# A change to a kernel

A Trainium2 kernel in raw Bass. Each change is traced through the code before it is run; then its result is given, and at the end why.

## The inputs

The reference program's inputs, by name, type and shape:

~~~text
x: float32 [4, 256, 128]
ctx_1024: float32 [4, 256, 128]
L0_attn_Wq: float32 [128, 128]
L0_attn_Wk: float32 [128, 128]
L0_attn_Wv: float32 [128, 128]
L0_attn_Wo: float32 [128, 128]
L0_xattn_W_kv: float32 [128, 256]
L0_xattn_W_q: float32 [128, 128]
L0_xattn_W_proj: float32 [128, 128]
L0_xattn_b_proj: float32 [128]
L0_ffn_gate_w: float32 [128, 8]
L0_ffn_w1: float32 [8, 128, 512]
L0_ffn_b1: float32 [8, 512]
L0_ffn_w2: float32 [8, 512, 128]
L0_ffn_b2: float32 [8, 128]
~~~

## The kernel

This version passes the check below. Parts that the changes do not touch are left out, as marked.

~~~python
from contextlib import ExitStack
import concourse.bass as bass
from concourse import mybir
ALU = mybir.AluOpType
ACT = mybir.ActivationFunctionType
AX_X = mybir.AxisListType.X
F32 = mybir.dt.float32
BF16 = mybir.dt.bfloat16
U32 = mybir.dt.uint32
NB, S, D = 4, 256, 128
P = 128
NT = S // P
NH, HD = 16, 8
NG, GH = 4, 4
NE, TOPK, FF = 8, 2, 512
NC = FF // P
NPART = 3
BLOCK = NPART * HD
ROWS = NPART * BLOCK
NFILL = NPART * NPART
MAXROW = ROWS
VW = 32
VC = HD + 1
NPAIR = NG // 2
SCALE = float(HD) ** -0.5
EPS = 1e-5
NHID = 4
NA = 3
UP_EARLY = 8
WARM = 16
MASKED = -2.0 ** 100
LARGEST = 2.0 ** 126
FFN_STEPS = ((-11, "u0"), (-10, "u1"), (-9, "u2"), (-8, "u3"), (-4, "u4"), (-3, "u5"), (-1, "u6"), (1, "u7 g0"),
             (2, "d0 g1 g2"), (3, "d1 d2 g3"), (4, "d3 g4 g5"), (5, "d4 s0 g6 g7"), (7, "u8 d5"), (8, "d6 u9 d7 d8"),
             (9, "s1 u10 d9 u11 d10 d11 s2"), (10, "u12 u13 d12 u14 d13 u15 d14 d15 s3"))
LAG = 11
NJOB = 2 * NB
GRP_UNITS = (3, 4)
def plan():
    extra, row_of = {}, {}
    def put(half, *step):
        extra.setdefault(half, []).append(step)
    start = [("keep_warm", 0, 0), ("ln_stats", 0, 0), ("constants", 0, 0), ("ln_apply", 0, 0), ("ln_turn", 0, 0),
             ("ln_stats", 0, 1), ("constants", 0, 1), ("ln_apply", 0, 1), ("qk_self", 0, 0), ("ln_turn", 0, 1),
             ("ctx_turn", 1, 0), ("ctx_turn", 1, 1), ("qk_cast", 0, 0), ("ln_stats", 0, 2), ("qk_self", 0, 1),
             ("ln_apply", 0, 2), ("ln_stats", 0, 3), ("stack_fill", 0, 0)]
    start += [("q_select", 0, 0, g, u) for g in range(2) for u in range(2)]
    start += [("ln_turn", 0, 2)]
    start += [("q_select", 0, 0, g, u) for g in range(2, NG) for u in range(2)]
    start += [("stack_put", 0, 1), ("stack_fill", 0, 1)]
    put(1, "v_self", 0, 0)
    put(2, "qk_self", 0, 2)
    put(2, "stack_get", 0, 1)
    put(3, "rope", 0, 2)
    put(3, "k_cross", 1, 0)
    put(4, "ln_apply", 0, 3)
# ... lines 57 to 70 left out
    put(9, "ctx_turn", 1, 3)
    put(10, "v_cross", 1, 2)
    put(12, "k_cross", 1, 3)
    put(13, "v_cross", 1, 3)
    put(13, "stack_write", 0, 3, 1)
    put(14, "stack_write", 0, 3, 0)
    put(16, "stack_read", 0, 3, 1)
    put(16, "stack_read", 0, 3, 0)
    for b in range(NB):
        put(16 + 3 * b, "k_split", 1, b)
        put(17 + 3 * b, "stack_write_k", 1, b)
    for b in range(1, NB):
        put(8 * b + 1, "v_self", 0, b)
# ... lines 84 to 104 left out
    last = 2 * NG * NJOB + LAG
    for half, names in FFN_STEPS:
# ... lines 107 to 115 left out
    for half in range(last + 24):
        units = []
        for kind, m in (("scores_max", half), ("scores_exp", half - LAG)):
# ... lines 119 to 122 left out
        if half in row_of:
            order.append(("max_rows", *row_of[half]))
        order += [step for _, step in sorted(units, key=lambda unit: unit[0])]
        if half in row_of:
# ... lines 127 to 133 left out
    count, total, steps = [0, 0], 0, []
# ... lines 135 to 143 left out
        st = dict(kind=kind, s=s, b=b, g=g[0] if g else 0, u=g[1] if len(g) > 1 else 0, misc=misc, unit=0,
                  norm=norms.get(kind, 0))
# ... lines 146 to 154 left out
def heads_of(g):
    k, j = divmod(g, 2)
    return [k * 2 * GH + 2 * i + j for i in range(GH)]
def unit_of(s, g, u):
    heads = heads_of(g)
    if s == 0 and u == 0:
        return heads, 0
    if s == 0:
        return heads[2 * (u - 1):2 * u], 1
    return heads[2 * (u % 2):2 * (u % 2) + 2], u // 2
def a_units_until(job):
    return sum(NG * GRP_UNITS[j // NB] for j in range(job + 1))
def b_units_until(group):
    return sum(GRP_UNITS[n // (NG * NB)] for n in range(group + 1))
def build(nc, x, ctx_in, w_self, w_cross, b_proj, rope, gate_w, w1_biases, w2, out):
    steps, a_total, b_total = plan()
    use = {(st["kind"], st["s"], st["b"]): st["misc"] for st in steps if st["misc"]}
    scratch = nc.dram_tensor("scratch", [2, NB, 2, NPART, P, S], BF16).ap()
    with ExitStack() as ctx:
        def sb(name, shape, dt=F32):
            return ctx.enter_context(nc.sbuf_tensor(name, shape, dt))
        def sem(name):
            return ctx.enter_context(nc.semaphore(name))
        def sems(name, n=NB):
            return [sem(f"{name}{i}") for i in range(n)]
        res = sb("res", [P, NB, NT, D])
# ... lines 181 to 184 left out
        gate_sb = sb("gate_sb", [P, NE])
        rope_sb = sb("rope_sb", [P, 2, S])
        bproj = sb("bproj", [P, D])
        ident = sb("ident", [P, P])
        ident16 = sb("ident16", [P, P], BF16)
        mask16 = sb("mask16", [P, GH, P], BF16)
        row_mask = sb("row_mask", [P, S])
        masked = sb("masked", [P, 2, 2 * S], BF16)
        mask16T = sb("mask16T", [P, GH, P], BF16)
        ones = sb("ones", [P, P])
        neg_half = sb("neg_half", [P, NT])
        euler = sb("euler", [P, NE])
        stats = sb("stats", [P, NB, NT, 6])
        mv = sb("mv", [P, NB, NT, 2])
        rstd = sb("rstd", [P, NB, NT])
# ... lines 200 to 202 left out
        rot = sb("rot", [P, 2, 2, 2, S])
        kc = sb("kc", [P, NB, S])
        hid = sb("hid", [P, NHID, NC, S])
        parts = hid[:, 0:3].rearrange("p n c t -> p (n c t)").bitcast(BF16).rearrange(
            "p (b w i t) -> p b w i t", b=NB, w=2, i=NPART)
        parts_ctx = sb("parts_ctx", [P, NB, NPART, S], BF16)
        stackQ = sb("stackQ", [MAXROW + 2, NB, NH, S], BF16)
        stackK = sb("stackK", [MAXROW + 2, NB, NH, S], BF16)
        ones16 = sb("ones16", [P, S], BF16)
        V = sb("V", [P, 2, NB, NT, NH // 2, 3 * VC])
        def values_in(s, b):
            both = V[:, s, b].rearrange("p t m c -> p (t m) c")
            whole = both[:, :, 0:HD]
            return bass.AP(whole.tensor, whole.offset, [whole.ap[0], whole.ap[1], [2 * VC, 2], [1, HD]])
        negmax = sb("negmax", [P, NB, NH, NT])
        maxT = sb("maxT", [NT * NH, NB, 2, P], BF16)
        E = sb("E", [P, 3, GH, NT, S])
        one_hot = E[:, 2].rearrange("p h t s -> p (h t s)").bitcast(BF16)[:, 0:NH * 5 * BLOCK].rearrange(
# ... lines 221 to 229 left out
        NW = 6
        w1s = sb("w1s", [P, NW, FF + NC])
        w2s = sb("w2s", [P, NW, NC, D])
        psA = ctx.enter_context(nc.psum_tensor("psA", [P, NA, 512], F32))
        psB = ctx.enter_context(nc.psum_tensor("psB", [P, 2, 512], F32))
        psV = ctx.enter_context(nc.psum_tensor("psV", [P, 512], F32))
        psM = ctx.enter_context(nc.psum_tensor("psM", [P, 2, 512], F32))
        def own_q(b):
            return 0 if b == 0 else 16
        def own_k(b):
            return 16 * NFILL if b < 2 else 16 * NPART
        def select_bank(pair):
            return (psA[:, 0], psA[:, 1], psA[:, 2], psA[:, 0], psB[:, 0], psB[:, 1], psA[:, 1], psA[:, 2])[pair]
        def up_bank(q):
            if q < UP_EARLY:
                return psA[:, q % 2]
            return (psA[:, 0], psA[:, 1], psB[:, 0], psB[:, 1])[(q - UP_EARLY) % 4]
        def sum_bank(b):
            return psA[:, 2] if b % 2 == 0 else psV
        x_in, ctx_loaded = sems("x_in"), sem("ctx_loaded")
        wQK_in, wVO_in, wC_in, rope_in = sem("wQK_in"), sem("wVO_in"), sem("wC_in"), sem("rope_in")
        gate_in, bproj_in = sem("gate_in"), sem("bproj_in")
        ident_set, row_mask_set, consts, v_init, v_zeroed = sem("ident_set"), sem("row_mask_set"), sem("consts"), sem("v_init"), sem("v_zeroed")
        ones16_set, ones_in = sem("ones16_set"), sem("ones_in")
        misc_full, misc_taken = sems("misc_full", 2), sems("misc_taken", 2)
        var_ready, rstd_ready, xn_ready = sem("var_ready"), sem("rstd_ready"), sem("xn_ready")
        parts_k_self, parts_q_self = sems("parts_k_self"), sems("parts_q_self")
        scr_k_self, scr_q_self = sems("scr_k_self"), sems("scr_q_self")
        parts_k, parts_q, scr_k = sems("parts_k"), sems("parts_q"), sems("scr_k")
        rope_first, qk_full = sem("rope_first"), sem("qk_full")
        first_sum, first_rest = sem("first_sum"), sem("first_rest")
        one_hot_zeroed, one_hot_set = sem("one_hot_zeroed"), sem("one_hot_set")
        q_selected, q_copied = sem("q_selected"), sem("q_copied")
        q_in, k_in, maxrow_in = sems("q_in"), sems("k_in"), sems("maxrow_in")
        a_full, a_taken = sem("a_full"), sem("a_taken")
# ... lines 265 to 275 left out
        def thrice(s, b, i, n):
            src = scratch[s, b, 0, i:i + n]
            return bass.AP(src.tensor, src.offset, [[NH * S, n * HD], [0, NPART], [1, NH * S]])
        block = ctx.enter_context(nc.Block())
        @block.sync
        def _(sp):
# ... lines 282 to 291 left out
            sp.dma_start(bproj[:, :], b_proj.partition_broadcast(P)).then_inc(bproj_in, 16)
            def write_parts(s, b, which, src, done):
                sp.dma_start(scratch[s, b, which].rearrange("i p t -> p i t"), src).then_inc(done, 16)
            def read_q(s, b):
                sp.dma_start(stackQ[0:ROWS, b], thrice(s, b, 0, NPART)).then_inc(q_in[b], 16)
            def fill_k(b, i, r, ready):
                sp.wait_ge(ready, r + 1)
                sp.dma_start(stackK[i * BLOCK + r:(i + 1) * BLOCK:NPART, b], parts[:, b, 1, r]).then_inc(k_in[b], 16)
            def fill_q(b, i, r, ready):
                sp.wait_ge(ready, i + 1)
                sp.dma_start(stackQ[i * BLOCK + r:(i + 1) * BLOCK:NPART, b], parts[:, b, 0, i]).then_inc(q_in[b], 16)
            def read_k(s, b):
                src = scratch[s, b, 1]
                by_part = bass.AP(src.tensor, src.offset, [[NH * S, HD], [P * S, NPART], [1, NH * S]])
                for i in range(NPART):
                    r = i * NPART * HD
                    sp.dma_start(stackK[r:r + NPART * HD, b], by_part).then_inc(k_in[b], 16)
            sp.wait_ge(ones16_set, 1)
            for i in range(2):
                half = ones16[i * P // 2:(i + 1) * P // 2, :]
                sp.dma_start(stackK[MAXROW + i:MAXROW + i + 1].rearrange("o b h t -> o (b h) t"),
                             half).then_inc(ones_in, 16)
            for st in steps:
                kind, s, b = st["kind"], st["s"], st["b"]
                if kind == "stack_fill" and s == 0:
                    for r in range(NPART):
                        for i in range(NPART if b > 0 or r == 0 else NPART - 1):
                            fill_k(b, i, r, parts_k_self[b])
                if kind == "stack_fill" and s == 1:
                    for i in range(NPART):
                        for r in range(NPART):
                            fill_q(b, i, r, parts_q[b])
                if kind == "stack_write":
                    which = st["g"]
                    sp.wait_ge((parts_q_self[b], parts_k_self[b])[which], NPART)
                    write_parts(s, b, which, parts[:, b, which], (scr_q_self[b], scr_k_self[b])[which])
                if kind == "stack_read":
                    which = st["g"]
                    sp.wait_ge((scr_q_self[b], scr_k_self[b])[which], 16)
                    if which == 1:
# ... lines 332 to 338 left out
                    sp.wait_ge(b_full, b_units_until(NG * (b + 1) - 1))
                    sp.wait_ge(scr_k[b], 16)
                    read_k(s, b)
                if kind == "max_rows":
                    bank, k = use[("max_turn", s, b)][0]
                    sp.wait_ge(misc_taken[bank], k)
                    for i in range(2):
                        sp.dma_start(stackQ[MAXROW + i:MAXROW + i + 1, b].rearrange("o h (t q) -> o (h t) q", t=NT),
                                     maxT[:, b, i, :]).then_inc(maxrow_in[b], 16)
                if kind == "route_pick":
                    sp.wait_ge(chosen, b + 1)
                    chosen_e = [sp.value_load(top_i[0:1, b, k:k + 1], min_val=0, max_val=NE - 1) for k in range(TOPK)]
                    for k, e in enumerate(chosen_e):
                        n = b * TOPK + k
                        if n >= NW:
# ... lines 354 to 370 left out
        def _(pool):
            own = [0]
            def then(ins):
                own[0] += 1
                ins.then_inc(pool_own, 1)
                pool.wait_ge(pool_own, own[0])
            def split(src, dst, ready):
                pool.tensor_copy(dst[:, 0], src).then_inc(ready, 1)
                pool.wait_ge(ready, 1)
                then(pool.tensor_tensor(src, src, dst[:, 0], ALU.subtract))
                pool.tensor_copy(dst[:, 1], src).then_inc(ready, 1)
                pool.wait_ge(ready, 2)
                pool.tensor_tensor(dst[:, 2], src, dst[:, 1], ALU.subtract).then_inc(ready, 1)
            def causal(m, sign):
                pool.affine_select(out=m[:, :, :], in_=m[:, :, :], compare_op=ALU.is_ge, fill=MASKED, base=0,
                                   pattern=[[0, GH], [-sign, P]], channel_multiplier=sign).then_inc(consts, 1)
            then(pool.memset(neg_half[:, :], -0.5))
            then(pool.memset(ident[:, :], 0.0))
            pool.affine_select(out=ident[:, :], in_=ident[:, :], compare_op=ALU.not_equal, fill=1.0, base=0,
                               pattern=[[-1, P]], channel_multiplier=1).then_inc(ident_set, 1)
            pool.memset(ones16[:, :], 1.0).then_inc(ones16_set, 1)
            v_pairs = V[:, :, :, :, :, :].rearrange("p w b t m c -> p (w b t m) c")
            pool.memset(v_pairs[:, :, HD:VC], 1.0).then_inc(v_init, 1)
            pool.memset(v_pairs[:, :, 3 * VC - 1:3 * VC], 1.0).then_inc(v_init, 1)
            pool.memset(ones[:, :], 1.0).then_inc(consts, 1)
            pool.memset(euler[:, :], 2.718281828459045).then_inc(consts, 1)
            pool.memset(ident16[:, :], 0.0)
            then(pool.memset(row_mask[:, :], 0.0))
            then(pool.memset(mask16[:, :, :], 0.0))
            def rsqrt_var(n, b):
                pool.wait_ge(var_ready, n + 1)
                then(pool.tensor_scalar(rstd[:, b, :], mv[:, b, :, 1], EPS, None, ALU.add))
                pool.tensor_tensor(rstd[:, b, :], rstd[:, b, :], neg_half[:, :], ALU.pow).then_inc(rstd_ready, 1)
                pool.wait_ge(rstd_ready, n + 1)
            for st in steps:
                kind, s, b, g, misc = st["kind"], st["s"], st["b"], st["g"], st["misc"]
                if kind == "ln_stats":
                    rsqrt_var(st["norm"], b)
                if kind == "constants" and b == 0:
                    pool.affine_select(out=ident16[:, :], in_=ident16[:, :], compare_op=ALU.not_equal, fill=1.0, base=0,
                                       pattern=[[-1, P]], channel_multiplier=1).then_inc(consts, 1)
                    pool.wait_ge(one_hot_zeroed, 1)
                    pool.wait_ge(consts, 3)
                    middle = one_hot[:, :, 2 * BLOCK:3 * BLOCK].rearrange("p h (d r) -> p h d r", r=NPART)
                    by_head = ident16[:, :].rearrange("p (d h o) -> p h d o", h=NH, o=1)
                    pool.tensor_copy(middle, by_head.to_broadcast([P, NH, HD, NPART])).then_inc(one_hot_set, 1)
                    causal(mask16, 1)
                    pool.wait_ge(consts, 4)
                    pool.tensor_copy(row_mask[:, P:S], mask16[:, 0, :]).then_inc(row_mask_set, 1)
                if kind == "constants" and b == 1:
                    pool.memset(v_pairs[:, :, VC:2 * VC], 0.0).then_inc(v_init, 1)
                    then(pool.memset(mask16T[:, :, :], 0.0))
                    causal(mask16T, -1)
                if kind == "rope" or (kind == "qk_self" and b == 1):
                    pool.wait_ge(rope_first, b + 1)
                    both = ((1, parts_k_self[b]), (0, parts_q_self[b]))
                    for w, ready in both if b > 1 else both[::-1]:
                        cs, sn = rot[:, b % 2, 0, w], rot[:, b % 2, 1, w]
                        then(pool.tensor_tensor(cs, cs, sn, ALU.add))
                        split(cs, parts[:, b, w], ready)
                if kind == "q_cross":
# ... lines 432 to 437 left out
                    pool.tensor_tensor(res[:, b], res[:, b],
                                       bproj[:, :].rearrange("p (o d) -> p o d", o=1).to_broadcast([P, NT, D]),
                                       ALU.add).then_inc(bias_added, 1)
                if kind == "k_split":
                    for bank, k in use[("k_cross", s, b)]:
# ... lines 443 to 449 left out
                if kind == "moe_up" and s == 0 and g == 0:
# ... lines 451 to 455 left out
                    both = b2all[:, 0:1, :].to_broadcast([P, NT, D])
                    pool.tensor_tensor(res[:, b], res[:, b], both, ALU.add).then_inc(bias2_added, 1)
        @block.vector
        def _(dve):
            own = [0]
            def then(ins):
                own[0] += 1
                ins.then_inc(dve_own, 1)
                dve.wait_ge(dve_own, own[0])
            def split(src, dst, ready):
                dve.tensor_copy(dst[:, 0], src).then_inc(ready, 1)
                dve.wait_ge(ready, 1)
                then(dve.tensor_tensor(src, src, dst[:, 0], ALU.subtract))
                dve.tensor_copy(dst[:, 1], src).then_inc(ready, 1)
                dve.wait_ge(ready, 2)
                dve.tensor_tensor(dst[:, 2], src, dst[:, 1], ALU.subtract).then_inc(ready, 1)
            def rope_terms(banks, out, sem_done):
                as_is, turned = (banks[:, n].rearrange("p (w t) -> p w t", w=2) for n in range(2))
                dve.tensor_tensor(out[:, 0], as_is, rope_sb[:, 0:1, :].to_broadcast([P, 2, S]), ALU.mult)
                dve.tensor_tensor(out[:, 1], turned, rope_sb[:, 1:2, :].to_broadcast([P, 2, S]),
                                  ALU.mult).then_inc(sem_done, 1)
            dve.memset(psV[:, :], 0.0).then_inc(v_zeroed, 1)
            dve.memset(one_hot[:, :, :], 0.0).then_inc(one_hot_zeroed, 1)
            for st in steps:
# ... lines 480 to 491 left out
                if kind == "ln_apply":
                    dve.wait_ge(rstd_ready, st["norm"] + 1)
                    for t in range(NT):
                        last = dve.tensor_scalar(xn[:, b, t, :], res[:, b, t, :], mv[:, b, t, 0:1], rstd[:, b, t:t + 1],
                                                 ALU.subtract, ALU.mult)
                    last.then_inc(xn_ready, 1)
                if kind == "rope" or (kind == "qk_self" and b < 2):
# ... lines 499 to 504 left out
                    if b < 2:
                        dve.wait_ge(rope_first, b + 1)
                        if b == 0:
                            both = ((1, parts_k_self[b]), (0, parts_q_self[b]))
                            for w, ready in both:
                                dve.tensor_tensor(rot[:, b, 0, w], rot[:, b, 0, w], rot[:, b, 1, w],
                                                  ALU.add).then_inc(first_sum, 1)
                            for n, (w, ready) in enumerate(both):
                                dve.wait_ge(first_sum, n + 1)
# ... lines 514 to 516 left out
                            for n, (w, ready) in enumerate(both):
                                dve.wait_ge(first_rest, n + 1)
                                dve.wait_ge(ready, 2)
                                dve.tensor_tensor(parts[:, b, w, 2], rot[:, b, 0, w], parts[:, b, w, 1],
                                                  ALU.subtract).then_inc(ready, 1)
                            continue
                if kind == "scores_max":
                    u, bank = st["u"], unit % NA
                    dve.wait_ge(a_full, unit + 1)
                    heads, t = unit_of(s, g, u)
                    nh = len(heads)
                    scores = psA[:, bank].rearrange("p (h k) -> p h k", h=nh)
                    if s == 0:
                        keys = (t + 1) * P
                        if unit == 0:
                            dve.wait_ge(row_mask_set, 1)
                        if unit >= 2:
                            dve.wait_ge(a_taken, unit - 1)
                        for i, h in enumerate(heads):
                            last = dve.tensor_tensor_reduce(out=masked[:, unit % 2, i * keys:(i + 1) * keys], in0=scores[:, i, 0:keys],
                                                            in1=row_mask[:, S - keys:S], scale=-1.0, scalar=LARGEST,
                                                            op0=ALU.add, op1=ALU.min,
                                                            accum_out=negmax[:, b, h, t:t + 1])
                        last.then_inc(a_taken, 1)
                        continue
                    dve.tensor_reduce(negmax[:, b, heads[0]:heads[-1] + 1:2, t], scores, AX_X, ALU.max, negate=True).then_inc(a_taken, 1)
                if kind == "max_rows":
                    bank, k = use[("max_turn", s, b)][0]
                    dve.wait_ge(misc_full[bank], k)
                    if s == 1:
                        dve.wait_ge(maxrow_in[b], 32)
                    m = psM[0:NT * NH, bank, 0:P]
                    then(dve.tensor_copy(maxT[:, b, 0, :], m))
                    dve.tensor_tensor(maxT[:, b, 1, :], m, maxT[:, b, 0, :], ALU.subtract).then_inc(misc_taken[bank], 1)
                if kind == "o_turn":
# ... lines 552 to 561 left out
                if kind == "o_proj":
# ... lines 563 to 566 left out
                    y = psM[:, bank, 0:S].rearrange("p (t d) -> p t d", t=NT)
                    dve.tensor_tensor(res[:, b], res[:, b], y, ALU.add).then_inc(misc_taken[bank], 1)
                    dve.wait_ge(misc_taken[bank], k)
                if kind == "route_mean":
# ... lines 571 to 602 left out
                if kind == "moe_out":
                    dve.wait_ge(down_done, 2 * TOPK * (b + 1))
                    dve.wait_ge(bias2_added, b + 1)
                    dve.tensor_tensor(res[:, b], res[:, b], sum_bank(b)[:, 0:S].rearrange("p (t d) -> p t d", t=NT),
                                      ALU.add).then_inc(y_taken, 1)
        @block.scalar
        def _(act):
            for st in steps:
                kind, s, b, g, misc, unit = st["kind"], st["s"], st["b"], st["g"], st["misc"], st["unit"]
                job = s * NB + b
                if kind == "ln_turn":
# ... lines 614 to 617 left out
                    else:
                        act.activation(xnT[:, b, :], psM[:, bank, 0:S], ACT.Copy,
                                       accum_out=seqsum[:, b, 0:1]).then_inc(misc_taken[bank], 1)
                if kind == "qk_cast":
                    for n, done in enumerate((first_sum, first_rest)):
# ... lines 623 to 625 left out
                if kind == "stack_fill" and s == 0 and b == 0:
                    for r in range(1, NPART):
                        act.wait_ge(parts_k_self[b], r + 1)
                        act.dma_start(stackK[2 * BLOCK + r:ROWS:NPART, b], parts[:, b, 1, r]).then_inc(k_in[b], 16)
                if kind == "q_select":
                    pair = 2 * g + st["u"]
                    h = heads_of(g)[2 * st["u"]]
                    act.wait_ge(q_selected, pair + 1)
                    act.activation(stackQ[0:ROWS, b, h:h + 3:2, :],
                                   select_bank(pair)[0:ROWS].rearrange("p (h t) -> p h t", h=2), ACT.Copy).then_inc(q_copied, 1)
                if kind == "stack_put":
                    act.wait_ge(parts_q_self[b], NPART)
                    act.dma_start(scratch[0, b, 0].rearrange("i p t -> p i t"),
                                  parts[:, b, 0]).then_inc(scr_q_self[b], 16)
                if kind == "stack_get":
                    act.wait_ge(scr_q_self[b], 16)
                    act.dma_start(stackQ[0:ROWS, b], thrice(s, b, 0, NPART)).then_inc(q_in[b], 16)
                if kind == "ctx_turn":
                    bank, k = misc[0]
# ... lines 645 to 656 left out
                if kind == "q_cross":
                    bank, k = misc[0]
                    act.wait_ge(misc_full[bank], k)
                    act.wait_ge(parts_q_self[2 + b] if b < 2 else parts_q[b - 2], NPART)
                    act.activation(rot[:, b % 2, 0, 0], psM[:, bank, 0:S], ACT.Copy).then_inc(misc_taken[bank], 1)
                if kind == "scores_exp":
                    grp = job * NG + g
                    u, bank = st["u"], unit % 2
                    if grp >= 3 and u == 0:
                        act.wait_ge(v_full, grp - 2)
                    act.wait_ge(b_full, unit + 1)
                    if s == 0 and u < 2:
                        dst = E[:, grp % 3, 2 * u:2 * u + 2, 0, :]
# ... lines 670 to 673 left out
                    act.activation(dst, psB[:, bank].rearrange("p (h q) -> p h q", h=dst.shape[1]), ACT.Exp,
                                   scale=SCALE).then_inc(b_taken, 1)
                if kind == "values" and g % 2 == 1:
                    grp = job * NG + g
                    act.wait_ge(v_full, grp + 1)
                    if g == 1 and job >= 2:
                        for bank, k in use[("o_turn", *divmod(job - 2, NB))]:
                            act.wait_ge(misc_full[bank], k)
                    act.activation(oT[:, job % 2, g // 2, :], psV[:, 0:S], ACT.Copy).then_inc(v_taken, 1)
                if kind == "o_back":
                    bank, k = misc[0]
                    act.wait_ge(misc_full[bank], k)
                    act.activation(oNT[:, job % 2, :], psM[:, bank, 0:S], ACT.Copy).then_inc(misc_taken[bank], 1)
                if kind in ("moe_up", "moe_gelu"):
                    n = b * TOPK + s
# ... lines 689 to 703 left out
        def _(pe):
            def misc_free(bank, k):
                if k > 1:
                    pe.wait_ge(misc_taken[bank], k - 1)
            def taken(kind, s, b):
                for bank, k in use[(kind, s, b)]:
                    pe.wait_ge(misc_taken[bank], k)
            def turn(src, bank):
                for t in range(NT):
                    last = pe.transpose(psM[:, bank, t * P:(t + 1) * P], src[:, t, :], ident[:, :])
                return last
            for st in steps:
# ... lines 716 to 720 left out
                if kind == "ln_turn":
                    if s == 0 and b == 0:
                        pe.wait_ge(ident_set, 1)
                    pe.wait_ge(xn_ready, st["norm"] + 1)
                    turn(xn[:, b], bank).then_inc(misc_full[bank], 1)
                if kind == "qk_self":
# ... lines 727 to 748 left out
                if kind == "k_cross":
# ... lines 750 to 752 left out
                    pe.matmul(psM[:, bank, 0:S], wC[:, 1, :], ctxT[:, b, :], start=True,
                              stop=True).then_inc(misc_full[bank], 1)
                if kind == "v_cross":
                    for t in range(NT):
# ... lines 757 to 759 left out
                if kind == "q_cross":
                    taken("ln_turn", 1, b)
                    pe.matmul(psM[:, bank, 0:S], wC[:, 0, :], xnT[:, b, :], start=True,
                              stop=True).then_inc(misc_full[bank], 1)
                if kind == "keep_warm":
                    pe.wait_ge(ones16_set, 1)
                    for _ in range(WARM):
                        pe.matmul(psA[:, 0, 0:S], ones16[:, 0:P], ones16[:, :], start=True, stop=True)
                if kind == "q_select":
# ... lines 769 to 775 left out
                    for i in range(NPART):
                        if pair == 0:
                            pe.wait_ge(parts_q_self[b], i + 1)
                        for n, h in enumerate(heads_of(g)[2 * st["u"]:2 * st["u"] + 2]):
                            first = (2 - i) * BLOCK
                            last = pe.matmul(select_bank(pair)[0:ROWS, n * S:(n + 1) * S], one_hot[:, h, first:first + ROWS],
                                             parts[:, b, 0, i], start=(i == 0 and n == 0), stop=(i == NPART - 1),
                                             skip_group_check=True)
                    last.then_inc(q_selected, 1)
                if kind == "scores_max":
                    u, bank = st["u"], unit % NA
                    if g == 0 and u == 0:
                        if job > 0:
                            pe.wait_ge(q_in[b], own_q(b) + 16 * NFILL * s)
                        pe.wait_ge(k_in[b], own_k(b) + 16 * NPART * s)
                    if unit >= NA:
                        pe.wait_ge(a_taken, unit - NA + 1)
                    else:
                        pe.wait_ge(q_copied, (4, 7, 8)[unit])
                    heads, t = unit_of(s, g, u)
                    keys = (t + 1) * P if s == 0 else S
                    for i, h in enumerate(heads):
                        last = pe.matmul(psA[:, bank, i * keys:(i + 1) * keys], stackQ[0:ROWS, b, h, t * P:(t + 1) * P],
                                         stackK[0:ROWS, b, h, 0:keys], start=True, stop=True)
                    last.then_inc(a_full, 1)
                if kind == "max_turn":
                    pe.wait_ge(a_taken, a_units_until(job))
                    pe.transpose(psM[0:NT * NH, bank, 0:P], negmax[:, b], ident[:, :]).then_inc(misc_full[bank], 1)
                if kind == "scores_exp":
                    u, bank = st["u"], unit % 2
                    if g == 0 and u == 0:
                        pe.wait_ge(maxrow_in[b], 32 * (s + 1))
                    if unit >= 2:
                        pe.wait_ge(b_taken, unit - 1)
                    if s == 0:
                        heads, t, q0 = (heads_of(g)[2 * u:2 * u + 2], 0, 0) if u < 2 else (heads_of(g), 1, P)
                    else:
                        heads, t = unit_of(s, g, u)
                        q0 = 0
                    n = S - q0
                    if unit == 0:
                        pe.wait_ge(ones_in, 32)
                        pe.wait_ge(consts, 5)
                    if unit < 2:
                        pe.wait_ge(rope_first, NB)
                    for i, h in enumerate(heads):
                        last = pe.matmul(psB[:, bank, i * n:(i + 1) * n], stackK[:, b, h, t * P:(t + 1) * P],
                                         stackQ[:, b, h, q0:S], start=(s == 1 or i == 0), stop=(s == 1),
                                         skip_group_check=True)
                    if s == 0:
                        blocks = psB[:, bank].rearrange("p (h q) -> p h q", h=len(heads))[:, :, 0:P]
                        last = pe.matmul(blocks, ident16[:, :], mask16T[:, 0:len(heads), :], start=False, stop=True,
                                         skip_group_check=True)
                    last.then_inc(b_full, 1)
                if kind == "values":
                    grp = job * NG + g
                    if grp == 0:
                        pe.wait_ge(v_init, 3)
                        pe.wait_ge(v_zeroed, 1)
                    elif g % 2 == 0:
                        pe.wait_ge(v_taken, grp // 2)
                    if g == 0:
# ... lines 838 to 848 left out
                if kind == "o_turn":
                    pe.wait_ge(v_taken, NPAIR * (job + 1))
                    for t in range(NT):
                        for i in range(NPAIR):
# ... lines 853 to 855 left out
                if kind == "o_back":
                    taken("o_turn", s, b)
                    turn(oN[:, job % 2], bank).then_inc(misc_full[bank], 1)
                if kind == "o_proj":
                    taken("o_back", s, b)
# ... lines 861 to 865 left out
                if kind == "route":
# ... lines 867 to 869 left out
                    pe.matmul(psM[:, bank, 0:NE], xn[:, b, 0, :], gate_sb[:, :], start=True,
                              stop=True).then_inc(misc_full[bank], 1)
                if kind == "moe_up":
                    n = b * TOPK + s
                    q = 2 * n + g
                    if q == 0:
                        taken("ln_turn", 2, b)
                        pe.wait_ge(a_taken, a_total)
                    elif 2 <= q < UP_EARLY + 2:
                        pe.wait_ge(up_taken, q - 1)
# ... lines 880 to 908 left out
def kernel(x, ctx_1024, L0_attn_Wq, L0_attn_Wk, L0_attn_Wv, L0_attn_Wo, L0_xattn_W_kv, L0_xattn_W_q,
# ... lines 910 to 936 left out
    args = [nc.dram_tensor(k, v.shape, mybir.dt.from_np(v.dtype), kind="ExternalInput").ap() for k, v in arrays.items()]
    out = nc.dram_tensor("out_dram", (NB, S, D), F32, kind="ExternalOutput").ap()
# ... lines 939 to 942 left out
~~~

## The check

Each version is built for the chip and then run in the instruction-level simulator with its race detector on. The run must end, and the outputs must be finite and agree with the reference within bounds. A version can fail by a data race, a semaphore race, a deadlock, NaN or inf, wrong values, a read of memory that it has not written, or a refusal by the build. The simulator fills memory that was never written with NaN and refuses most reads of bytes that still belong to an earlier tile. The race detector takes semaphore waits and drains, with what follows from them, as order. Queue order serves between TensorE's matmuls and transposes, except in the row-tile case below; on another engine it does not order a compute instruction's write after an earlier compute instruction's read, whatever the distance. It also counts as data races, when nothing orders them, two engines on one PSUM bank and 32-partition quadrant, reads included; two matmuls from different row tiles of one tiling mode into one bank and quadrant; and two Pool instructions in which different Q7 cores both read or both write the same 16 partitions, the cores being counted from each operand's start partition. A wait on an engine's compute instruction covers its earlier compute instructions. Most reads of SBUF or PSUM bytes last written under another tensor's name are refused, padding included.

## Change 1, to the kernel above

~~~diff
--- before.py
+++ after.py
@@ -19,6 +19,9 @@
 ROWS = NPART * BLOCK
 NFILL = NPART * NPART
 MAXROW = ROWS
+KEPT = 48
+CAUSAL = ROWS + KEPT
+STEP = 3
 VW = 32
 VC = HD + 1
 NPAIR = NG // 2
@@ -29,7 +32,8 @@
 UP_EARLY = 8
 WARM = 16
 MASKED = -2.0 ** 100
-LARGEST = 2.0 ** 126
+KEY_STEPS = ((3, 2.0 ** 24), (2, 2.0 ** -76), (1, 0.0))
+QUERY_STEPS = ((3, -2.0 ** -74), (2, -2.0 ** 26), (1, -2.0 ** 126), (0, 0.0))
 FFN_STEPS = ((-11, "u0"), (-10, "u1"), (-9, "u2"), (-8, "u3"), (-4, "u4"), (-3, "u5"), (-1, "u6"), (1, "u7 g0"),
              (2, "d0 g1 g2"), (3, "d1 d2 g3"), (4, "d3 g4 g5"), (5, "d4 s0 g6 g7"), (7, "u8 d5"), (8, "d6 u9 d7 d8"),
              (9, "s1 u10 d9 u11 d10 d11 s2"), (10, "u12 u13 d12 u14 d13 u15 d14 d15 s3"))
@@ -47,7 +51,7 @@
     start += [("q_select", 0, 0, g, u) for g in range(2) for u in range(2)]
     start += [("ln_turn", 0, 2)]
     start += [("q_select", 0, 0, g, u) for g in range(2, NG) for u in range(2)]
-    start += [("stack_put", 0, 1), ("stack_fill", 0, 1)]
+    start += [("stack_put", 0, 1), ("stack_keep", 0, 0, 2), ("stack_fill", 0, 1), ("stack_keep", 0, 2, 1)]
     put(1, "v_self", 0, 0)
     put(2, "qk_self", 0, 2)
     put(2, "stack_get", 0, 1)
@@ -74,6 +78,7 @@
     put(13, "v_cross", 1, 3)
     put(13, "stack_write", 0, 3, 1)
     put(14, "stack_write", 0, 3, 0)
+    put(14, "stack_keep", 0, 3, 1)
     put(16, "stack_read", 0, 3, 1)
     put(16, "stack_read", 0, 3, 0)
     for b in range(NB):
@@ -188,9 +193,8 @@
         ident = sb("ident", [P, P])
         ident16 = sb("ident16", [P, P], BF16)
         mask16 = sb("mask16", [P, GH, P], BF16)
-        row_mask = sb("row_mask", [P, S])
-        masked = sb("masked", [P, 2, 2 * S], BF16)
-        mask16T = sb("mask16T", [P, GH, P], BF16)
+        kept_k = sb("kept_k", [KEPT, NT, P], BF16)
+        kept_q = sb("kept_q", [KEPT, NT, P], BF16)
         ones = sb("ones", [P, P])
         neg_half = sb("neg_half", [P, NT])
         euler = sb("euler", [P, NE])
@@ -206,8 +210,8 @@
         parts = hid[:, 0:3].rearrange("p n c t -> p (n c t)").bitcast(BF16).rearrange(
             "p (b w i t) -> p b w i t", b=NB, w=2, i=NPART)
         parts_ctx = sb("parts_ctx", [P, NB, NPART, S], BF16)
-        stackQ = sb("stackQ", [MAXROW + 2, NB, NH, S], BF16)
-        stackK = sb("stackK", [MAXROW + 2, NB, NH, S], BF16)
+        stackQ = sb("stackQ", [CAUSAL, NB, NH, S], BF16)
+        stackK = sb("stackK", [CAUSAL, NB, NH, S], BF16)
         ones16 = sb("ones16", [P, S], BF16)
         V = sb("V", [P, 2, NB, NT, NH // 2, 3 * VC])
         def values_in(s, b):
@@ -249,8 +253,8 @@
         x_in, ctx_loaded = sems("x_in"), sem("ctx_loaded")
         wQK_in, wVO_in, wC_in, rope_in = sem("wQK_in"), sem("wVO_in"), sem("wC_in"), sem("rope_in")
         gate_in, bproj_in = sem("gate_in"), sem("bproj_in")
-        ident_set, row_mask_set, consts, v_init, v_zeroed = sem("ident_set"), sem("row_mask_set"), sem("consts"), sem("v_init"), sem("v_zeroed")
-        ones16_set, ones_in = sem("ones16_set"), sem("ones_in")
+        ident_set, consts, v_init, v_zeroed = sem("ident_set"), sem("consts"), sem("v_init"), sem("v_zeroed")
+        ones16_set, kept_set, kept_in = sem("ones16_set"), sem("kept_set"), sems("kept_in")
         misc_full, misc_taken = sems("misc_full", 2), sems("misc_taken", 2)
         var_ready, rstd_ready, xn_ready = sem("var_ready"), sem("rstd_ready"), sem("xn_ready")
         parts_k_self, parts_q_self = sems("parts_k_self"), sems("parts_q_self")
@@ -306,11 +310,6 @@
                 for i in range(NPART):
                     r = i * NPART * HD
                     sp.dma_start(stackK[r:r + NPART * HD, b], by_part).then_inc(k_in[b], 16)
-            sp.wait_ge(ones16_set, 1)
-            for i in range(2):
-                half = ones16[i * P // 2:(i + 1) * P // 2, :]
-                sp.dma_start(stackK[MAXROW + i:MAXROW + i + 1].rearrange("o b h t -> o (b h) t"),
-                             half).then_inc(ones_in, 16)
             for st in steps:
                 kind, s, b = st["kind"], st["s"], st["b"]
                 if kind == "stack_fill" and s == 0:
@@ -321,6 +320,13 @@
                     for i in range(NPART):
                         for r in range(NPART):
                             fill_q(b, i, r, parts_q[b])
+                if kind == "stack_keep":
+                    n = st["g"]
+                    for stack, kept in ((stackQ, kept_q), (stackK, kept_k)):
+                        sp.wait_ge(kept_set, len(KEY_STEPS) + len(QUERY_STEPS) + 1)
+                        src = kept[:, :, :].rearrange("r n q -> r (n q)").rearrange("r (o q) -> r o q", o=1)
+                        sp.dma_start(stack[ROWS:CAUSAL, b:b + n].rearrange("r b h q -> r (b h) q"),
+                                     src.to_broadcast([KEPT, n * NH, S])).then_inc(kept_in[b], 16)
                 if kind == "stack_write":
                     which = st["g"]
                     sp.wait_ge((parts_q_self[b], parts_k_self[b])[which], NPART)
@@ -342,6 +348,8 @@
                 if kind == "max_rows":
                     bank, k = use[("max_turn", s, b)][0]
                     sp.wait_ge(misc_taken[bank], k)
+                    if s == 0 and b == 0:
+                        sp.wait_ge(kept_in[0], 32)
                     for i in range(2):
                         sp.dma_start(stackQ[MAXROW + i:MAXROW + i + 1, b].rearrange("o h (t q) -> o (h t) q", t=NT),
                                      maxT[:, b, i, :]).then_inc(maxrow_in[b], 16)
@@ -374,6 +382,7 @@
                 own[0] += 1
                 ins.then_inc(pool_own, 1)
                 pool.wait_ge(pool_own, own[0])
+            made = [0]
             def split(src, dst, ready):
                 pool.tensor_copy(dst[:, 0], src).then_inc(ready, 1)
                 pool.wait_ge(ready, 1)
@@ -395,8 +404,14 @@
             pool.memset(ones[:, :], 1.0).then_inc(consts, 1)
             pool.memset(euler[:, :], 2.718281828459045).then_inc(consts, 1)
             pool.memset(ident16[:, :], 0.0)
-            then(pool.memset(row_mask[:, :], 0.0))
             then(pool.memset(mask16[:, :, :], 0.0))
+            def stairs(rows, steps):
+                for least, below in steps:
+                    pool.affine_select(out=rows[:, :, :], in_=rows[:, :, :], compare_op=ALU.is_ge, fill=below,
+                                       base=2 * STEP - least, pattern=[[0, NT], [1, P]],
+                                       channel_multiplier=-STEP).then_inc(kept_set, 1)
+                    made[0] += 1
+                    pool.wait_ge(kept_set, made[0])
             def rsqrt_var(n, b):
                 pool.wait_ge(var_ready, n + 1)
                 then(pool.tensor_scalar(rstd[:, b, :], mv[:, b, :, 1], EPS, None, ALU.add))
@@ -415,12 +430,13 @@
                     by_head = ident16[:, :].rearrange("p (d h o) -> p h d o", h=NH, o=1)
                     pool.tensor_copy(middle, by_head.to_broadcast([P, NH, HD, NPART])).then_inc(one_hot_set, 1)
                     causal(mask16, 1)
-                    pool.wait_ge(consts, 4)
-                    pool.tensor_copy(row_mask[:, P:S], mask16[:, 0, :]).then_inc(row_mask_set, 1)
                 if kind == "constants" and b == 1:
                     pool.memset(v_pairs[:, :, VC:2 * VC], 0.0).then_inc(v_init, 1)
-                    then(pool.memset(mask16T[:, :, :], 0.0))
-                    causal(mask16T, -1)
+                    then(pool.memset(kept_k[:, :, :], 2.0 ** 124))
+                    then(pool.memset(kept_q[:, :, :], 0.0))
+                    stairs(kept_k, KEY_STEPS)
+                    stairs(kept_q, QUERY_STEPS)
+                    pool.memset(kept_k[0:2], 1.0).then_inc(kept_set, 1)
                 if kind == "rope" or (kind == "qk_self" and b == 1):
                     pool.wait_ge(rope_first, b + 1)
                     both = ((1, parts_k_self[b]), (0, parts_q_self[b]))
@@ -526,20 +542,8 @@
                     heads, t = unit_of(s, g, u)
                     nh = len(heads)
                     scores = psA[:, bank].rearrange("p (h k) -> p h k", h=nh)
-                    if s == 0:
-                        keys = (t + 1) * P
-                        if unit == 0:
-                            dve.wait_ge(row_mask_set, 1)
-                        if unit >= 2:
-                            dve.wait_ge(a_taken, unit - 1)
-                        for i, h in enumerate(heads):
-                            last = dve.tensor_tensor_reduce(out=masked[:, unit % 2, i * keys:(i + 1) * keys], in0=scores[:, i, 0:keys],
-                                                            in1=row_mask[:, S - keys:S], scale=-1.0, scalar=LARGEST,
-                                                            op0=ALU.add, op1=ALU.min,
-                                                            accum_out=negmax[:, b, h, t:t + 1])
-                        last.then_inc(a_taken, 1)
-                        continue
-                    dve.tensor_reduce(negmax[:, b, heads[0]:heads[-1] + 1:2, t], scores, AX_X, ALU.max, negate=True).then_inc(a_taken, 1)
+                    keys = (t + 1) * P if s == 0 else S
+                    dve.tensor_reduce(negmax[:, b, heads[0]:heads[-1] + 1:2, t], scores[:, :, 0:keys], AX_X, ALU.max, negate=True).then_inc(a_taken, 1)
                 if kind == "max_rows":
                     bank, k = use[("max_turn", s, b)][0]
                     dve.wait_ge(misc_full[bank], k)
@@ -787,6 +791,10 @@
                     if g == 0 and u == 0:
                         if job > 0:
                             pe.wait_ge(q_in[b], own_q(b) + 16 * NFILL * s)
+                        if job == 0:
+                            pe.wait_ge(consts, 4)
+                        elif s == 0:
+                            pe.wait_ge(kept_in[b if b > 1 else 0], 32)
                         pe.wait_ge(k_in[b], own_k(b) + 16 * NPART * s)
                     if unit >= NA:
                         pe.wait_ge(a_taken, unit - NA + 1)
@@ -794,9 +802,21 @@
                         pe.wait_ge(q_copied, (4, 7, 8)[unit])
                     heads, t = unit_of(s, g, u)
                     keys = (t + 1) * P if s == 0 else S
+                    if s == 1 or b == 0:
+                        spans = [(0, keys, ROWS)]
+                    else:
+                        spans = [(k, P, CAUSAL if k == t * P else ROWS) for k in range(0, keys, P)]
+                    by_product = s == 0 and b == 0
                     for i, h in enumerate(heads):
-                        last = pe.matmul(psA[:, bank, i * keys:(i + 1) * keys], stackQ[0:ROWS, b, h, t * P:(t + 1) * P],
-                                         stackK[0:ROWS, b, h, 0:keys], start=True, stop=True)
+                        for k, n, rows in spans:
+                            last = pe.matmul(psA[:, bank, i * keys + k:i * keys + k + n],
+                                             stackQ[0:rows, b, h, t * P:(t + 1) * P], stackK[0:rows, b, h, k:k + n],
+                                             start=(not by_product or i == 0), stop=not by_product,
+                                             skip_group_check=True)
+                    if by_product:
+                        blocks = psA[:, bank].rearrange("p (h k) -> p h k", h=len(heads))[:, :, t * P:(t + 1) * P]
+                        last = pe.matmul(blocks, ident16[:, :], mask16[:, 0:len(heads), :], start=False, stop=True,
+                                         skip_group_check=True)
                     last.then_inc(a_full, 1)
                 if kind == "max_turn":
                     pe.wait_ge(a_taken, a_units_until(job))
@@ -814,18 +834,18 @@
                         q0 = 0
                     n = S - q0
                     if unit == 0:
-                        pe.wait_ge(ones_in, 32)
-                        pe.wait_ge(consts, 5)
+                        pe.wait_ge(kept_in[0], 32)
                     if unit < 2:
                         pe.wait_ge(rope_first, NB)
+                    if s == 1:
+                        spans = [(0, S, MAXROW + 2)]
+                    else:
+                        spans = [(q, P, CAUSAL if q == t * P else MAXROW + 2) for q in range(q0, S, P)]
                     for i, h in enumerate(heads):
-                        last = pe.matmul(psB[:, bank, i * n:(i + 1) * n], stackK[:, b, h, t * P:(t + 1) * P],
-                                         stackQ[:, b, h, q0:S], start=(s == 1 or i == 0), stop=(s == 1),
-                                         skip_group_check=True)
-                    if s == 0:
-                        blocks = psB[:, bank].rearrange("p (h q) -> p h q", h=len(heads))[:, :, 0:P]
-                        last = pe.matmul(blocks, ident16[:, :], mask16T[:, 0:len(heads), :], start=False, stop=True,
-                                         skip_group_check=True)
+                        for q, w, rows in spans:
+                            last = pe.matmul(psB[:, bank, i * n + q - q0:i * n + q - q0 + w],
+                                             stackK[0:rows, b, h, t * P:(t + 1) * P], stackQ[0:rows, b, h, q:q + w],
+                                             start=True, stop=True)
                     last.then_inc(b_full, 1)
                 if kind == "values":
                     grp = job * NG + g
~~~

### Trace

1. Hunks in order.
 - Constants: KEPT=48, CAUSAL=72+48=120, STEP=3, `KEY_STEPS`, `QUERY_STEPS`; `LARGEST` goes.
 - Plan: `stack_keep` for (b=0, n=2), (b=2, n=1), and at half 14 (b=3, n=1).
 - SBUF: `row_mask`, `masked`, `mask16T` go; `kept_k`, `kept_q` come; the stacks grow from 74 to 120 partitions.
 - Semaphores: `row_mask_set`, `ones_in` go; `kept_set`, `kept_in[4]` come.
 - SP: ones DMAs go; `stack_keep` DMAs come; one wait at `max_rows`.
 - Pool: `stairs`, and `consts` loses its fifth increment.
 - DVE: `scores_max` becomes one `tensor_reduce` for both s.
 - PE: `scores_max` (psA) and `scores_exp` (psB) use spans; a mask product is now used only for job 0's maximum.

2. Space. Per partition the change removes 1024 + 2048 + 1024 bytes and adds 512 + 512. The stacks grow only in partitions, to 120 of 128. No pressure.

3. Values of `stairs`. The tested expression is `6 - least + c - 3r`. With m = r-2 and d = c-3m, each step fills where d < least. Keys start at 2^124: d>=3 gives 2^124, d=2 gives 2^24, d=1 gives 2^-76, d<=0 gives 0. Queries start at 0: d>=3 gives 0, d=2 gives -2^-74, d=1 gives -2^26, d=0 gives -2^126, d<0 gives 0. Each query meets exactly one nonzero row. Query 127 has m=42, r=44, inside 48. Rows 45 to 47 are zero on the query side.

4. Is the product causal? For d_q=0, key d=0 gives 0 and d=1 gives -2^50. For d_q=1, key d=1 gives -2^-50 and d=2 gives -2^50. For d_q=2, key d=1 gives -2^-150, d=2 gives -2^-50 and d>=3 gives -2^50. Allowed keys shift by nothing that matters; every key after the query is masked.

5. What of the far keys? Query -2^126 with key 2^24 is -2^150, and with 2^124 it is -2^250; query -2^26 with key 2^124 is -2^150. These exceed fp32, so such scores become -inf in PSUM. Does that make NaN? All operands are finite, so every other row gives 0 times finite = 0. Only one causal row is nonzero, so there is no opposite infinity. The maximum always includes the diagonal, so `negmax` is finite. `ACT.Exp` sees -inf, and the Trainium skill gives the result for exp as 0 at -Inf (ScalarE: Activation LUTs). So E is 0 there and outputs stay finite. Whether the run objects to an infinite intermediate in PSUM is not shown; the stated demand is finite outputs. This stays as residual risk.

6. Rows 72 and 73. `pool.memset(kept_k[0:2], 1.0)` makes the key side ones, replacing the old ones DMAs. On the query side r=0 has d=c+6 and r=1 has d=c+3, both zero. So the maximum of jobs 1 to 3 with 120 rows adds 0 there, before `max_rows` puts the max halves in. The cross pass reads `MAXROW + 2` = 74 rows for exp and 72 for the maximum, so no causal row enters.

7. Pool order. `then(memset kept_q)` also covers the kept_k memset. Each in-place select increments `kept_set` and waits for `made`: 1, 2, 3, then 4 to 7. The final memset makes 8. SP waits for 3+4+1 = 8. All operands start at partition 0, so Q7 cores keep to their own partitions. Removing the `row_mask` memset leaves `then(memset mask16)`, which covers the ident16 memset before it.

8. `consts` counting: ones 1, euler 2, ident16 3, mask16 4. The PE now waits for 4 at job 0, reachable and covering both ident16 and mask16. The printed wait for 5 is gone.

9. `stack_keep` DMA. Destination `[72:120, b:b+n]` viewed as [48, 16n, 256]; source [48,1,256] broadcast to the same shape. The partition stays in dim 0, bytes are contiguous in q, and each destination element is named once. n=2 gives 48*32 = 1536 runs, far from the limit of 65,535 per engine. A source may repeat.

10. Who waits for it? Two DMAs raise `kept_in[b]` to 32, and all waits are for the full 32. Job 0's maximum reads only rows 0:72 of the stacks, disjoint from rows 72:120. Job 1 waits for `kept_in[0]`, job 2 for `kept_in[2]`, job 3 for `kept_in[3]`. Exp unit 0 waits for `kept_in[0]`; exp for b=2, 3 depends on `maxrow_in[b]`, which follows PE work that already waited. The cross jobs come later.

11. Can `max_rows` overwrite rows 72, 73 unordered with the keep DMA? For b=0 SP waits `kept_in[0]` 32 itself, which serves b=1 too. For b=2 SP waits `misc_taken`, behind DVE, behind the PE's `max_turn`, behind the PE's wait on `kept_in[2]`. b=3 is alike. The new PE reads of rows 72, 73 in jobs 1 to 3 finish before `a_units_until(job)` is met, which precedes `max_turn`. Ordered.

12. Deadlock? SP stalls at the first `stack_keep` until Pool finishes `constants` b=1. Pool's printed waits before that are `var_ready` 1 and 2, `one_hot_zeroed` and its own counts; none needs a later SP fill. DVE's statistics need loads issued before the loop. The half-14 step comes before job 3's maximum, near half 24. The omitted part of `plan` only sorts these; nothing printed gives `stack_keep` a bank.

13. PE groups, job 0: i=0 has start=True, which clears the bank's bits; later heads have start=False on disjoint columns and overwrite. The mask matmul then adds where bits are set. For u=0, 4 heads of 128, block 0:128; for u=1, 2, 2 heads of 256, block 128:256. mask16 keeps q-k >= 0 with q on partitions, matching the output. Both 72- and 128-row matmuls start at row 0 on the TensorE queue.

14. PE groups, jobs 1 to 3: t=1 gives spans (0,128,72 rows) and (128,128,120 rows). Each is a complete group on its own columns, so a later clear of bits loses nothing. Exp: u=0, 1 give n=256 with spans q=0 (120 rows) and q=128 (74 rows); u=2 gives four heads of 128 with 120 rows. Offsets `i*n + q - q0` end at 512. Key and query blocks use the same in-block index because both halves of kept are equal.

15. DVE. `scores[:, :, 0:keys]` is 4x128 or 2x256 and the output slice with step 2 has 4 or 2 heads, so shapes agree. `negate=True` gives -max, as the old min of negated scores did. The removed wait on `a_taken` guarded only `masked`. `a_taken` still rises once per unit, so `unit - NA + 1` holds.

16. Weighing. No race, count or index fault is found. The riskiest new access is SP's write of stackQ rows 72, 73 over the keep DMA, closed by `sp.wait_ge(kept_in[0], 32)` and the PE's `kept_in` waits. The open risk is the -inf of step 5, were intermediates required to be finite. The forecast is a pass, with non-finite values as the alternative.

Verdict before the run: it passes the check (chance of passing: 66 in 100).

### Result

The version produced NaN or inf.

~~~text
NonfiniteError: psA has 21504 nonfinite elements, 32.8125%
~~~

## Trying a fix

Step 5 found it. The bank has 65536 elements; per head 2709 pairs at -2^126 and 2667 at -2^26 overflow, and four heads make psA's 21504. A repair must keep every product finite; changing the shared levels also covers psB.

~~~diff
--- before.py
+++ after.py
@@ -33,6 +33,6 @@
 WARM = 16
 MASKED = -2.0 ** 100
-KEY_STEPS = ((3, 2.0 ** 24), (2, 2.0 ** -76), (1, 0.0))
-QUERY_STEPS = ((3, -2.0 ** -74), (2, -2.0 ** 26), (1, -2.0 ** 126), (0, 0.0))
+KEY_STEPS = ((3, 2.0 ** 10), (2, 2.0 ** -42), (1, 0.0))
+QUERY_STEPS = ((3, -2.0 ** -42), (2, -2.0 ** 10), (1, -2.0 ** 62), (0, 0.0))
 FFN_STEPS = ((-11, "u0"), (-10, "u1"), (-9, "u2"), (-8, "u3"), (-4, "u4"), (-3, "u5"), (-1, "u6"), (1, "u7 g0"),
              (2, "d0 g1 g2"), (3, "d1 d2 g3"), (4, "d3 g4 g5"), (5, "d4 s0 g6 g7"), (7, "u8 d5"), (8, "d6 u9 d7 d8"),
@@ -433,5 +433,5 @@
                 if kind == "constants" and b == 1:
                     pool.memset(v_pairs[:, :, VC:2 * VC], 0.0).then_inc(v_init, 1)
-                    then(pool.memset(kept_k[:, :, :], 2.0 ** 124))
+                    then(pool.memset(kept_k[:, :, :], 2.0 ** 62))
                     then(pool.memset(kept_q[:, :, :], 0.0))
                     stairs(kept_k, KEY_STEPS)
~~~

The largest product is now -2^124, the weakest masking product -2^20, and the largest shift of an allowed score -2^-32. All levels are powers of two, exact in BF16. Masked scores still give zero after `ACT.Exp` unless real scores near 2^20. No count, wait or size changes. The remaining risk is a fault in the new `scores_exp` spans, or later work, that the stop in psA hid; the printed order looks sound. Chance of passing: 86 in 100.

The patched version passed the check.

The run confirms that the check passes once every product of the two tables stays finite; the patched version was not run on a chip. The patch cures the fault at its source and adds no wait. It gives up margin: the weakest masking product falls from 2^50 to 2^20 in magnitude, and the largest shift of an allowed score grows from 2^-50 to 2^-32. `psB` uses the same tables, so no other printed place needs mending.

## Why change 1 failed

The deciding rule is that a nonfinite value on the way can fail the check, not only one in the outputs: the message names `psA`, and the check lists NaN or inf as a failure without limiting it to outputs. Before the change each mask term was a single finite `MASKED`, -2^100, added by `row_mask` or multiplied by the ones of `ident16`. On a chip, harm is unclear (not run): the Trainium skill's ScalarE page gives exp(-Inf) = 0 and the diagonal keeps the maximum finite.

The trace in hindsight. Step 5 went wrong. It computed the failing products and saw the infinity, then let it go because "the stated demand is finite outputs". That assumed that only outputs are examined. Counting the query and key pairs whose product reaches 2^128 would have predicted the message's count as well. Step 16 repeated the error by ranking this as an open risk below a pass. Steps 3 and 4 hold: the row values and the finite products are right. Step 5's reasoning that no NaN follows and that exp turns -inf into 0 also stands, provided that TensorE writes -inf on overflow; it bears on final values, not on this check.

To carry over. When a mask is built as a product of two factor tables in a matmul, multiply the largest magnitudes that meet in one row, including masked pairs, and require each PSUM result to stay below 2^128. An infinity that later steps would absorb still fails a check that inspects intermediates.
